# A change to a kernel

A Trainium2 kernel in Tile for eight cores. Each change is traced through the code before it is run; then its result is given, and at the end why.

## The inputs

From the reference program:

~~~python
kernel_name = 'mk_adj_preln_d2_adj_r2_e06740'
~~~

The reference program's inputs, by name, type and shape, before any split over the cores:

~~~text
x: bfloat16 [16, 512, 256]
adj: bfloat16 [16, 512, 512]
nodemask: bfloat16 [16, 512]
L0_gnn_Wq_w: bfloat16 [256, 256]
L0_gnn_Wq_b: bfloat16 [256]
L0_gnn_Wk_w: bfloat16 [256, 256]
L0_gnn_Wk_b: bfloat16 [256]
L0_gnn_Wv_w: bfloat16 [256, 256]
L0_gnn_Wv_b: bfloat16 [256]
L1_gnn_Wqk: bfloat16 [256, 512]
L1_gnn_Wv: bfloat16 [256, 256]
~~~

## The kernel

This version passes the check below.

~~~python
from contextlib import ExitStack
import concourse.bass as bass
from concourse import mybir
from concourse.libnrt import (
    PhysicalAddress,
    get_dma_mask_from_physical,
    logical_to_physical_core_id,
)
from concourse.masks import make_identity
BF = mybir.dt.bfloat16
F32 = mybir.dt.float32
ACT = mybir.ActivationFunctionType
ALU = mybir.AluOpType
AX = mybir.AxisListType
ENG = mybir.EngineType
NB = 2
N = 512
D = 256
T = 4
P = 128
PIECES = [
    [(0, 0, 128), (1, 0, 128), (2, 0, 128), (3, 0, 128)],
    [(0, 0, 128), (1, 0, 128), (2, 0, 128), (3, 0, 128)],
]
def input_shard_spec():
    ax = ("core_a", "core_b", "hbm")
    return {
        "x": (ax, None, None),
        "adj": (ax, None, None),
        "nodemask": (ax, None),
    }
def kernel(tc, ins, outs):
    nc = tc.nc
    out = outs[0]
    with (
        tc.sbuf_pool(name="const", bufs=1) as cp,
        tc.sbuf_pool(name="big", bufs=1) as bp,
        tc.sbuf_pool(name="work", bufs=2) as wp,
        tc.psum_pool(name="ptr", bufs=2) as ptr,
        tc.psum_pool(name="pmm", bufs=3) as pmm,
        tc.psum_pool(name="pv", bufs=1) as pv,
        tc.psum_pool(name="psm", bufs=1) as psm,
    ):
        nc.scalar.preload_act_table_set("natural_log_exp_and_others")
        xs, aT = [], []
        for b in range(NB):
            xs.append(bp.tile([P, T, D], BF, name=f"x{b}"))
            aT.append(bp.tile([P, T, N], BF, name=f"aT{b}"))
        wq = cp.tile([P, 2, D], BF, name="wq")
        wk = cp.tile([P, 2, D], BF, name="wk")
        wv = cp.tile([P, 2, D], BF, name="wv")
        wT = cp.tile([P, 4, D], BF, name="wT")
        g1 = cp.tile([P, 2, D], BF, name="g1")
        wv1 = cp.tile([P, 2, D], BF, name="wv1")
        bq = cp.tile([P, 2], BF, name="bq")
        bvb = cp.tile([P, D], BF, name="bvb")
        bvp = cp.tile([P, 2], BF, name="bvp")
        mask = cp.tile([P, NB, T], BF, name="mask")
        def load_x(b):
            nc.sync.dma_start(out=xs[b][:], in_=ins["x"][b].rearrange("(t p) d -> p t d", t=T))
        def load_adj(b):
            nc.sync.dma_start_transpose(out=aT[b][:], in_=ins["adj"][b])
        ones = cp.tile([P, P], BF, name="ones")
        nc.vector.memset(ones[:], 1.0)
        for hf in range(2):
            nc.sync.dma_start(out=xs[0][:, 2 * hf:2 * hf + 2], in_=ins["x"][0].rearrange("(t p) d -> p t d", t=T)[:, 2 * hf:2 * hf + 2])
        nc.sync.dma_start(out=wq[:], in_=ins["L0_gnn_Wq_w"][:, :].rearrange("(b p) d -> p b d", p=P))
        nc.sync.dma_start(out=wk[:], in_=ins["L0_gnn_Wk_w"][:, :].rearrange("(b p) d -> p b d", p=P))
        nc.sync.dma_start(out=wv[:], in_=ins["L0_gnn_Wv_w"][:, :].rearrange("(b p) d -> p b d", p=P))
        load_x(1)
        nc.sync.dma_start(out=wv1[:], in_=ins["L1_gnn_Wv"][:, :].rearrange("(p b) o -> p b o", b=2))
        load_adj(0)
        nc.sync.dma_start_transpose(out=wT[:], in_=ins["L1_gnn_Wqk"][:, :])
        load_adj(1)
        nc.gpsimd.dma_start(out=bq[:], in_=ins["L0_gnn_Wq_b"][:].rearrange("(b p) -> p b", p=P))
        nc.gpsimd.dma_start(out=bvp[:], in_=ins["L0_gnn_Wv_b"][:].rearrange("(b p) -> p b", p=P))
        nc.gpsimd.dma_start(out=bvb[:], in_=ins["L0_gnn_Wv_b"][:].unsqueeze(0).to_broadcast([P, D]))
        cmat = cp.tile([P, 2, D], BF, name="cmat")
        nc.vector.memset(cmat[:], -1.0 / D)
        ident = cp.tile([P, P], F32, name="ident")
        make_identity(nc, ident[:])
        for o in range(2):
            blk = cmat[:, o, o * P:(o + 1) * P]
            nc.gpsimd.affine_select(out=blk, in_=blk, compare_op=ALU.not_equal, fill=1.0 - 1.0 / D, base=0, pattern=[[-1, P]], channel_multiplier=1)
        mcol = cp.tile([P, 2], BF, name="mcol")
        nc.gpsimd.memset(mcol[:, 0:1], 1.0 / D)
        nc.gpsimd.memset(mcol[:, 1:2], -1.0 / D)
        nc.gpsimd.dma_start(out=mask[:], in_=ins["nodemask"][:, :].rearrange("b (t p) -> p b t", t=T))
        identb = cp.tile([P, P], BF, name="identb")
        make_identity(nc, identb[:])
        eps = cp.tile([P, 1], F32, name="eps")
        nc.vector.memset(eps[:], 1e-5)
        onesf = cp.tile([P, P], F32, name="onesf")
        nc.gpsimd.memset(onesf[:], 1.0)
        vs = [cp.tile([P, T, D + 2], BF, name=f"vs{b}") for b in range(NB)]
        for b in range(NB):
            nc.gpsimd.memset(vs[b][:, :, D:D + 1], 1.0)
        maskf = cp.tile([P, NB, T], F32, name="maskf")
        mscale = cp.tile([P, NB, T], F32, name="mscale")
        mine = [bp.tile([P, T, D], BF, name=f"mine{b}") for b in range(NB)]
        recv = [[bp.tile([P, 7, D], BF, name=f"recv{b}{c}") for c in range(len(PIECES[b]))] for b in range(NB)]
        def mine_t(b, t):
            return mine[b][:, t, :]
        G = cp.tile([P, 2, 2, P], BF, name="G")
        u = cp.tile([P, 4], F32, name="u")
        wvT = cp.tile([P, 2, D + 2], BF, name="wvT")
        def warm(n):
            pw = psm.tile([P, P], F32, tag="sm", name="pwarm")
            for _ in range(n):
                nc.tensor.matmul(pw[:], ones[:], ones[:])
        def prep0():
            pg = pmm.tile([P, 2, D], F32, tag="mm", name="pg")
            for a in range(2):
                for o in range(2):
                    nc.tensor.matmul(pg[:, a, :], wq[:, o, a::2], wk[:, o, :], start=o == 0, stop=o == 1)
            nc.scalar.copy(G[:], pg[:].rearrange("p a (k b) -> p a b k", b=2))
        def prepv():
            pw = pmm.tile([P, 2, D], F32, tag="mm", name="pw")
            for a in range(2):
                for o in range(2):
                    nc.tensor.matmul(pw[:, a, :], wv[:, o, a::2], cmat[:, o, :], start=o == 0, stop=o == 1)
            return pw
        def prepm(pw):
            pm = psm.tile([P, 6], F32, tag="sm", name="pwm")
            for a in range(2):
                for o in range(2):
                    nc.tensor.matmul(pm[:, a:a + 1], wv[:, o, a::2], mcol[:, 0:1], start=o == 0, stop=o == 1)
            for a in range(2):
                for o in range(2):
                    nc.tensor.matmul(pm[:, 2 + a:3 + a], wk[:, o, a::2], bq[:, o:o + 1], start=o == 0, stop=o == 1)
            for o in range(2):
                nc.tensor.matmul(pm[:, 4:6], bvp[:, o:o + 1].to_broadcast([P, P]), mcol[:], start=o == 0, stop=o == 1)
            nc.scalar.copy(wvT[:, :, :D], pw[:])
            nc.scalar.copy(u[:], pm[:, 2:])
            nc.scalar.copy(wvT[:, :, D], pm[:, :2])
        def prep1b():
            pg = pmm.tile([P, 2, D], F32, tag="mm", name="pg1")
            for a in range(2):
                for o in range(2):
                    nc.tensor.matmul(pg[:, a, :], wT[:, o, a::2], wT[:, 2 + o, :], start=o == 0, stop=o == 1)
            nc.scalar.copy(g1[:].rearrange("p a (c j) -> p a j c", c=2), pg[:].rearrange("p a (j c) -> p a j c", c=2))
        def tiles(shape, dt, name):
            return [bp.tile(shape, dt, name=f"{name}{b}") for b in range(NB)]
        hna = tiles([P, T, D], BF, "hna")
        hTa = tiles([P, N, 2], BF, "hTa")
        xb = tiles([P, T, D + 2], F32, "xb")
        yT = tiles([P, 2, N], BF, "yT")
        pr = tiles([P, T, N], BF, "pr")
        x1 = tiles([P, T, D], F32, "x1")
        x1c = [bp.tile([P, T, D], BF, name="x1c0"), bp.tile([P, T, D + 2], BF, name="x1c1")]
        mx1 = cp.tile([P, T], F32, name="mx1")
        xd = bp.tile([P, T, 2, P], BF, name="xd")
        hTb = [bp.tile([P, T, 2, P], BF, name="hTb0"), bp.tile([P, N, 2], BF, name="hTb1")]
        hm = tiles([P, T, D], BF, "hm")
        qs = tiles([P, T, D], F32, "qs")
        wl = tiles([P, T], F32, "wl")
        mv = tiles([P, T, 2], F32, "mv")
        rs = [[bp.tile([P, T], F32, name=f"rs{k}{b}") for b in range(NB)] for k in range(2)]
        ssq = tiles([P, T], F32, "ssq")
        neg = tiles([P, T], F32, "neg")
        mr = tiles([P, T], F32, "mr")
        msr = tiles([P, T], F32, "msr")
        for b in range(NB):
            nc.gpsimd.memset(xb[b][:, :, D:D + 1], 0.0)
        bvc = cp.tile([P, D], F32, name="bvc")
        def stats(b, ts):
            sts = []
            for t in ts:
                st = wp.tile([P, 6], F32, name="st", bufs=8)
                nc.vector.bn_stats(st[:], xs[b][:, t, :])
                sts.append(st)
            for t, st in zip(ts, sts):
                nc.vector.bn_aggr(mv[b][:, t, :], st[:])
        def rstd(b, t0, t1):
            nc.scalar.activation(rs[0][b][:, t0:t1], mv[b][:, t0:t1, 1], ACT.Ln, bias=eps[:])
            nc.scalar.activation(rs[0][b][:, t0:t1], rs[0][b][:, t0:t1], ACT.Exp, scale=-0.5)
        def norm(b, t):
            nc.vector.tensor_scalar(hna[b][:, t, :], xs[b][:, t, :], mv[b][:, t, 0:1], rs[0][b][:, t:t + 1], ALU.subtract, ALU.mult)
        exs = {}
        def trans(hn, half):
            ph = ptr.tile([P, 2 * P], F32, tag="tr", name="ph")
            for k in range(2):
                nc.tensor.transpose(ph[:, k * P:(k + 1) * P], hn[:, 2 * half + k, :D].bitcast(F32), ident[:])
            return ph
        def trans_all(hn):
            ph = ptr.tile([P, N], F32, tag="tr", name="ph")
            for t in range(T):
                nc.tensor.transpose(ph[:, t * P:(t + 1) * P], hn[:, t, :D].bitcast(F32), ident[:])
            return ph
        def relu(hT, ph, half, eng):
            dst = hT[:, half * 2 * P:(half + 1) * 2 * P, :] if half is not None else hT[:]
            dst = dst.rearrange("p n a -> p (n a)")
            if eng == "a":
                nc.scalar.activation(dst, ph[:].bitcast(BF), ACT.Relu)
            else:
                nc.vector.tensor_scalar(dst, ph[:].bitcast(BF), 0.0, 0.0, ALU.max, ALU.add)
        def negate(b):
            nc.gpsimd.tensor_scalar(neg[b][:], mv[b][:, :, 0], -1.0, 0.0, ALU.mult, ALU.add)
        def center_x(b):
            for t in range(T):
                nc.gpsimd.tensor_scalar(xb[b][:, t, :D], xs[b][:, t, :], neg[b][:, t:t + 1], 1.0, ALU.add, ALU.mult)
        def bias_center():
            nc.gpsimd.tensor_scalar(bvc[:], bvb[:], u[:, 3:4], 1.0, ALU.add, ALU.mult)
        def mean_x(b):
            nc.gpsimd.tensor_copy(xb[b][:, :, D + 1], mv[b][:, :, 0])
        def masks():
            nc.gpsimd.tensor_copy(maskf[:], mask[:])
            nc.gpsimd.tensor_scalar(mscale[:], mask[:], 1.0 / 16.0, 0.0, ALU.mult, ALU.add)
        def proj_y(b, bb):
            py = pmm.tile([P, N], F32, tag="mm", name="py")
            for a in range(2):
                nc.tensor.matmul(py[:], G[:, a, bb, :], hTa[b][:, :, a], start=a == 0, stop=a == 1)
            nc.scalar.activation(yT[b][:, bb, :], py[:], ACT.Identity, bias=u[:, bb:bb + 1])
        def proj_y_halves(b):
            for half in range(2):
                py = pmm.tile([P, 2, N // 2], F32, tag="mm", name=f"py{half}")
                cols = slice(half * N // 2, (half + 1) * N // 2)
                for bb in range(2):
                    for a in range(2):
                        nc.tensor.matmul(py[:, bb, :], G[:, a, bb, :], hTa[b][:, cols, a], start=a == 0, stop=a == 1)
                for bb in range(2):
                    nc.scalar.activation(yT[b][:, bb, cols], py[:, bb, :], ACT.Identity, bias=u[:, bb:bb + 1])
        def proj_v(b, half):
            pvv = pv.tile([P, 2, D], F32, tag=f"v2{half}", name="pvv")
            for k in range(2):
                t = half * 2 + k
                for a in range(2):
                    nc.tensor.matmul(pvv[:, k, :], hTa[b][:, t * P:(t + 1) * P, a], wvT[:, a, :D], start=a == 0, stop=a == 1)
            nc.vector.tensor_tensor(vs[b][:, half * 2:half * 2 + 2, :D], pvv[:], bvc[:].unsqueeze(1).to_broadcast([P, 2, D]), ALU.add)
        def proj_vm(b):
            pvm = psm.tile([P, T], F32, tag="sm", name="pvm")
            for t in range(T):
                for a in range(2):
                    nc.tensor.matmul(pvm[:, t:t + 1], hTa[b][:, t * P:(t + 1) * P, a], wvT[:, a, D:D + 1], start=a == 0, stop=a == 1)
            nc.scalar.activation(vs[b][:, :, D + 1], pvm[:], ACT.Identity, bias=u[:, 2:3])
        def score(b, s, c):
            if c == 0:
                exs[b, s] = wp.tile([P, 2, N], BF, name="ex")
            tk = 2 * s + c
            ps = pmm.tile([P, N], F32, tag="mm", name="ps")
            for a in range(2):
                nc.tensor.matmul(ps[:], hTa[b][:, tk * P:(tk + 1) * P, a], yT[b][:, a, :], start=a == 0, stop=a == 1)
            nc.scalar.activation(exs[b, s][:, c], ps[:], ACT.Exp)
        def weights(b, s):
            nc.vector.tensor_tensor(pr[b][:, 2 * s:2 * s + 2], exs[b, s][:], aT[b][:, 2 * s:2 * s + 2], ALU.mult)
        def attend(b, t, pool=pmm, tag="mm"):
            po = pool.tile([P, D + 2], F32, tag=tag, name="po")
            for tk in range(T):
                nc.tensor.matmul(po[:], pr[b][:, tk, t * P:(t + 1) * P], vs[b][:, tk, :], start=tk == 0, stop=tk == T - 1)
            return po
        def recip(po):
            rd = wp.tile([P, 1], F32, name="rd", bufs=6)
            nc.vector.reciprocal(rd[:], po[:, D:D + 1])
            return rd
        def parity(ap):
            return ap.rearrange("p (c j) -> p j c", c=2)
        def paired(ap):
            return ap.rearrange("p (j c) -> p j c", c=2)
        def residual0(t, po, prev):
            rd = recip(po)
            if prev:
                mean0(*prev)
            nc.vector.scalar_tensor_tensor(parity(x1c[0][:, t, :]), paired(po[:, :D]), rd[:], paired(xb[0][:, t, :D]), ALU.mult, ALU.add)
            return t, po, rd
        def mean0(t, po, rd):
            nc.vector.scalar_tensor_tensor(mx1[:, t:t + 1], po[:, D + 1:D + 2], rd[:], xb[0][:, t, D + 1:D + 2], ALU.mult, ALU.add)
        def restore0(t):
            nc.gpsimd.tensor_scalar(paired(x1[0][:, t, :]), parity(x1c[0][:, t, :]), mx1[:, t:t + 1], 1.0, ALU.add, ALU.mult)
        def residual(t, po, rd):
            nc.vector.scalar_tensor_tensor(x1c[1][:, t, :], po[:], rd[:], xb[1][:, t, :], ALU.mult, ALU.add)
        def restore(t):
            nc.gpsimd.tensor_scalar(x1[1][:, t, :], x1c[1][:, t, :D], x1c[1][:, t, D + 1:D + 2], 1.0, ALU.add, ALU.mult)
        def flip():
            nc.sync.dma_start_transpose(out=xd[:].rearrange("p t c n -> p (t c) n"), in_=x1c[0][:].rearrange("p t d -> p (t d)"))
        def relu_flip(half):
            nc.vector.tensor_scalar(hTb[0][:, 2 * half:2 * half + 2], xd[:, 2 * half:2 * half + 2], 0.0, 0.0, ALU.max, ALU.add)
        def hT1(b, t, a):
            return hTb[1][:, t * P:(t + 1) * P, a] if b else hTb[0][:, t, a, :]
        def square(b, t):
            sq = wp.tile([P, D], BF, name="sq")
            nc.scalar.activation(sq[:], x1c[b][:, t, :D], ACT.Square, accum_out=ssq[b][:, t:t + 1])
        def scales_act(b):
            r = rs[1][b]
            nc.scalar.activation(r[:], ssq[b][:], ACT.Ln, bias=eps[:], scale=1.0 / D)
            nc.scalar.activation(r[:], r[:], ACT.Exp, scale=-0.5)
        def scales_mul(b):
            nc.vector.tensor_tensor(mr[b][:], rs[1][b][:], maskf[:, b, :], ALU.mult)
            nc.gpsimd.tensor_tensor(msr[b][:], rs[1][b][:], mscale[:, b, :], ALU.mult)
        def masked(b, t):
            nc.vector.tensor_scalar(hm[b][:, t, :], x1c[b][:, t, :D], 0.0, mr[b][:, t:t + 1], ALU.max, ALU.mult)
        def proj_q(b, half):
            pq = pmm.tile([P, 2, D], F32, tag="mm", name="pq")
            for k in range(2):
                t = half * 2 + k
                for a in range(2):
                    nc.tensor.matmul(pq[:, k, :], hT1(b, t, a), g1[:, a, :], start=a == 0, stop=a == 1)
            dst = qs[b][:, half * 2:half * 2 + 2, :]
            if b:
                dst = dst.rearrange("p k (j c) -> p k c j", c=2)
                nc.scalar.copy(dst, pq[:].rearrange("p k (c j) -> p k c j", c=2))
            else:
                nc.scalar.copy(dst, pq[:])
        def agg(b, t, pool=pmm, tag="mm"):
            pa = pool.tile([P, D], F32, tag=tag, name="pagg")
            for tj in range(T):
                nc.tensor.matmul(pa[:], aT[b][:, tj, t * P:(t + 1) * P], hm[b][:, tj, :], start=tj == 0, stop=tj == T - 1)
            return pa
        def weigh(b, t, pa):
            junk = wp.tile([P, D], BF, name="junk")
            nc.vector.scalar_tensor_tensor(junk[:], qs[b][:, t, :], msr[b][:, t:t + 1], pa[:], ALU.mult, ALU.mult, accum_out=wl[b][:, t:t + 1])
        def proj_v2(b, half):
            pvh = pv.tile([P, 2, D], F32, tag=f"v2{half}", name="pvh")
            for k in range(2):
                t = 2 * half + k
                for a in range(2):
                    nc.tensor.matmul(pvh[:, k, :], hT1(b, t, a), wv1[:, a, :], start=a == 0, stop=a == 1)
            return [pvh[:, 0, :], pvh[:, 1, :]]
        def soft_max(b):
            mx = wp.tile([P, 1], BF, name="mx")
            nc.vector.tensor_reduce(mx[:], wl[b][:], AX.X, ALU.max)
            return mx
        def soft_bcast(mx):
            pm = psm.tile([P, P], F32, tag="sm", name="pm")
            nc.tensor.matmul(pm[:], mx[:].to_broadcast([P, P]), identb[:])
            return pm
        def soft1(b, pm):
            gm = wp.tile([P, 1], F32, name="gm")
            nc.vector.tensor_reduce(gm[:], pm[:], AX.X, ALU.max, negate=True)
            es = wp.tile([P, T], F32, name="es")
            sm = wp.tile([P, 1], F32, name="sm1")
            nc.scalar.activation(es[:], wl[b][:], ACT.Exp, bias=gm[:], accum_out=sm[:])
            return es, sm
        def soft_total(sm):
            pt = psm.tile([P, 1], F32, tag="sm", name="ptot")
            nc.tensor.matmul(pt[:], onesf[:], sm[:])
            return pt
        def soft_inv(pt):
            ri = wp.tile([P, 1], F32, name="ri")
            nc.vector.reciprocal(ri[:], pt[:])
            return ri
        def soft_scale(es, ri):
            nc.vector.tensor_scalar(es[:], es[:], ri[:], 0.0, ALU.mult, ALU.add)
        def final(b, v2, es, t):
            nc.vector.scalar_tensor_tensor(mine_t(b, t), v2[t], es[:, t:t + 1], x1[b][:, t, :], ALU.mult, ALU.add)
        def ship(cc, sems, b, own1):
            for arm in tc.SwitchCoreId([ENG.Pool, ENG.SP], n=256):
                rank = arm.logical % 8
                base = arm.logical - rank
                zero = logical_to_physical_core_id(base, arm.node_id_4)
                if rank:
                    pa = PhysicalAddress.from_phys(zero, node_id=arm.node_id_4)
                    for c, (t, lo, hi) in enumerate(PIECES[b]):
                        cc.remote_dma(
                            recv[b][c][lo:hi, rank - 1], mine[b][lo:hi, t], remote_sem=sems[c], pid=pa.pnc, routing_id=pa.rid,
                            dma_engine_mask=get_dma_mask_from_physical(arm.pa.phys, zero),
                        )
                else:
                    total = 0
                    for r in range(1, 8):
                        src = logical_to_physical_core_id(base + r, arm.node_id_4)
                        total += bin(get_dma_mask_from_physical(src, zero)).count("1")
                    cc.wait_entry_barrier(synchronizes=[recv[b][c][lo:hi] for c, (t, lo, hi) in enumerate(PIECES[b])])
                    dst = out[:, :, :].rearrange("(r b) (t p) d -> b p r t d", b=NB, t=T)[b]
                    def own(h):
                        nc.sync.dma_start(out=dst[:, 0, 2 * h:2 * h + 2], in_=mine[b][:, 2 * h:2 * h + 2])
                    for c, (t, lo, hi) in enumerate(PIECES[b]):
                        if c == 0:
                            own(0)
                        if c == own1:
                            own(1)
                        got = recv[b][c][lo:hi]
                        cc.wait_inc(sems[c], total, acquire=[got])
                        nc.sync.dma_start(out=dst[lo:hi, 1:, t], in_=got)
        with ExitStack() as stack:
            stack.enter_context(tc.manual_schedule(engines={ENG.PE, ENG.Activation, ENG.DVE, ENG.Pool}))
            warm(31)
            stats(0, (0, 1))
            rstd(0, 0, 2)
            stats(0, (2, 3))
            rstd(0, 2, 4)
            prep0()
            norm(0, 0)
            norm(0, 1)
            ph = trans(hna[0], 0)
            norm(0, 2)
            norm(0, 3)
            sts = [wp.tile([P, 6], F32, name=f"sx{t}") for t in range(T)]
            nc.vector.bn_stats(sts[0][:], xs[1][:, 0, :])
            relu(hTa[0], ph, 0, "a")
            pw = prepv()
            ph = trans(hna[0], 1)
            prepm(pw)
            negate(0)
            center_x(0)
            bias_center()
            relu(hTa[0], ph, 1, "v")
            for t in (1, 2, 3):
                nc.vector.bn_stats(sts[t][:], xs[1][:, t, :])
            for t in range(T):
                nc.vector.bn_aggr(mv[1][:, t, :], sts[t][:])
            proj_y_halves(0)
            negate(1)
            rstd(1, 0, T)
            proj_v(0, 0)
            for t in (2, 3):
                norm(1, t)
            proj_v(0, 1)
            for t in (0, 1):
                nc.gpsimd.tensor_scalar(hna[1][:, t, :], xs[1][:, t, :], neg[1][:, t:t + 1], rs[0][1][:, t:t + 1], ALU.add, ALU.mult)
            mean_x(0)
            masks()
            score(0, 0, 0)
            score(0, 0, 1)
            weights(0, 0)
            score(0, 1, 0)
            score(0, 1, 1)
            weights(0, 1)
            proj_vm(0)
            ph = trans_all(hna[1])
            relu(hTa[1], ph, None, "a")
            prep1b()
            center_x(1)
            mean_x(1)
            prev = None
            for t in range(T):
                po = attend(0, t)
                prev = residual0(t, po, prev)
                if t:
                    restore0(t - 1)
            flip()
            mean0(*prev)
            restore0(3)
            for t in range(3):
                square(0, t)
            proj_y(1, 0)
            square(0, 3)
            proj_y(1, 1)
            proj_v(1, 0)
            proj_v(1, 1)
            proj_vm(1)
            scales_act(0)
            scales_mul(0)
            cc = stack.enter_context(tc.collective(
                replica_groups=[list(range(8))],
                shared_outs=[recv[b][c][lo:hi] for b in range(NB) for c, (t, lo, hi) in enumerate(PIECES[b])],
                sems=sum(map(len, PIECES)),
            ))
            for half in range(2):
                for t in (2 * half, 2 * half + 1):
                    masked(0, t)
                if half == 0:
                    relu_flip(0)
                    relu_flip(1)
            for s in range(2):
                score(1, s, 0)
                score(1, s, 1)
                weights(1, s)
            for half in range(2):
                proj_q(0, half)
            for t in range(T):
                pa = agg(0, t)
                weigh(0, t, pa)
            po0 = attend(1, 0)
            po1 = attend(1, 1)
            rd0 = recip(po0)
            mx = soft_max(0)
            residual(0, po0, rd0)
            restore(0)
            pm = soft_bcast(mx)
            rd1 = recip(po1)
            es0, sm0 = soft1(0, pm)
            nc.gpsimd.tensor_tensor(es0[:], es0[:], rs[1][0][:], ALU.mult)
            square(1, 0)
            residual(1, po1, rd1)
            restore(1)
            square(1, 1)
            po2 = attend(1, 2)
            po3 = attend(1, 3, ptr, "tr")
            rd2 = recip(po2)
            residual(2, po2, rd2)
            square(1, 2)
            pt = soft_total(sm0)
            rd3 = recip(po3)
            ri = soft_inv(pt)
            residual(3, po3, rd3)
            v20 = proj_v2(0, 0)
            ph = trans(x1c[1], 0)
            v20 += proj_v2(0, 1)
            nc.gpsimd.tensor_scalar(es0[:], es0[:], ri[:], 1.0, ALU.mult, ALU.mult)
            square(1, 3)
            scales_act(1)
            final(0, v20, es0, 0)
            relu(hTb[1], ph, 0, "v")
            ph = trans(x1c[1], 1)
            relu(hTb[1], ph, 1, "v")
            nc.vector.tensor_tensor(mr[1][:], rs[1][1][:], maskf[:, 1, :], ALU.mult)
            for t in range(2):
                masked(1, t)
            for t in (2, 3):
                nc.scalar.activation(hm[1][:, t, :], x1c[1][:, t, :D], ACT.Relu, scale=mr[1][:, t:t + 1])
            nc.vector.tensor_tensor(msr[1][:], rs[1][1][:], mscale[:, 1, :], ALU.mult)
            final(0, v20, es0, 1)
            final(0, v20, es0, 2)
            final(0, v20, es0, 3)
            for half in range(2):
                proj_q(1, half)
            for t in range(T):
                pa = agg(1, t, ptr, "tr") if t % 2 else agg(1, t)
                weigh(1, t, pa)
            v21 = proj_v2(1, 0)
            pm = soft_bcast(soft_max(1))
            ship(cc, cc.sems[:len(PIECES[0])], 0, 1)
            restore(2)
            restore(3)
            v21 += proj_v2(1, 1)
            vr = [wp.tile([P, D], F32, name=f"vr{t}") for t in range(2)]
            for t in range(2):
                nc.scalar.mul(vr[t][:], v21[t], rs[1][1][:, t:t + 1])
            es1, sm1 = soft1(1, pm)
            pt = soft_total(sm1)
            esr = wp.tile([P, T], F32, name="esr")
            nc.vector.tensor_tensor(esr[:], es1[:], rs[1][1][:], ALU.mult)
            sv = [wp.tile([P, D], F32, name=f"sv{t}") for t in range(T)]
            for t in range(T):
                if t < 2:
                    nc.scalar.mul(sv[t][:], vr[t][:], es1[:, t:t + 1])
                else:
                    nc.scalar.mul(sv[t][:], v21[t], esr[:, t:t + 1])
            ri = soft_inv(pt)
            for t in range(T):
                nc.vector.scalar_tensor_tensor(mine_t(1, t), sv[t][:], ri[:], x1[1][:, t, :], ALU.mult, ALU.add)
            ship(cc, cc.sems[len(PIECES[0]):], 1, 0)
~~~

## The check

Each version is built for the chip and then run in the instruction-level simulator with its race detector on. The run must end, and the outputs must be finite and agree with the reference within bounds. A version can fail by a data race, a semaphore race, a deadlock, NaN or inf, wrong values, a read of memory that it has not written, or a refusal by the build. The simulator fills memory that was never written with NaN and refuses most reads of bytes that still belong to an earlier tile. Tile gives a tile its slot at its first write; tiles of one tag take their slots in the order in which the code first writes them, while other ready work may be reordered; a deadlock over slots is found when the kernel is built.

## Change 1, to the kernel above

~~~diff
--- before.py
+++ after.py
@@ -120,7 +120,7 @@
                 for o in range(2):
                     nc.tensor.matmul(pw[:, a, :], wv[:, o, a::2], cmat[:, o, :], start=o == 0, stop=o == 1)
             return pw
-        def prepm(pw):
+        def prepm():
             pm = psm.tile([P, 6], F32, tag="sm", name="pwm")
             for a in range(2):
                 for o in range(2):
@@ -130,9 +130,11 @@
                     nc.tensor.matmul(pm[:, 2 + a:3 + a], wk[:, o, a::2], bq[:, o:o + 1], start=o == 0, stop=o == 1)
             for o in range(2):
                 nc.tensor.matmul(pm[:, 4:6], bvp[:, o:o + 1].to_broadcast([P, P]), mcol[:], start=o == 0, stop=o == 1)
-            nc.scalar.copy(wvT[:, :, :D], pw[:])
+            return pm
+        def evac_v(pw, pm):
             nc.scalar.copy(u[:], pm[:, 2:])
             nc.scalar.copy(wvT[:, :, D], pm[:, :2])
+            nc.scalar.copy(wvT[:, :, :D], pw[:])
         def prep1b():
             pg = pmm.tile([P, 2, D], F32, tag="mm", name="pg1")
             for a in range(2):
@@ -212,14 +214,14 @@
                 nc.tensor.matmul(py[:], G[:, a, bb, :], hTa[b][:, :, a], start=a == 0, stop=a == 1)
             nc.scalar.activation(yT[b][:, bb, :], py[:], ACT.Identity, bias=u[:, bb:bb + 1])
         def proj_y_halves(b):
+            py = [pmm.tile([P, N], F32, tag="mm", name=f"py{bb}") for bb in range(2)]
             for half in range(2):
-                py = pmm.tile([P, 2, N // 2], F32, tag="mm", name=f"py{half}")
                 cols = slice(half * N // 2, (half + 1) * N // 2)
                 for bb in range(2):
                     for a in range(2):
-                        nc.tensor.matmul(py[:, bb, :], G[:, a, bb, :], hTa[b][:, cols, a], start=a == 0, stop=a == 1)
-                for bb in range(2):
-                    nc.scalar.activation(yT[b][:, bb, cols], py[:, bb, :], ACT.Identity, bias=u[:, bb:bb + 1])
+                        nc.tensor.matmul(py[bb][:, cols], G[:, a, bb, :], hTa[b][:, cols, a], start=a == 0, stop=a == 1)
+            nc.scalar.activation(yT[b][:, 0, :], py[0][:], ACT.Identity, bias=u[:, 0:1])
+            nc.vector.tensor_scalar(yT[b][:, 1, :], py[1][:], u[:, 1:2], 0.0, ALU.add, ALU.add)
         def proj_v(b, half):
             pvv = pv.tile([P, 2, D], F32, tag=f"v2{half}", name="pvv")
             for k in range(2):
@@ -389,11 +391,12 @@
             relu(hTa[0], ph, 0, "a")
             pw = prepv()
             ph = trans(hna[0], 1)
-            prepm(pw)
+            pm = prepm()
             negate(0)
             center_x(0)
             bias_center()
-            relu(hTa[0], ph, 1, "v")
+            relu(hTa[0], ph, 1, "a")
+            evac_v(pw, pm)
             for t in (1, 2, 3):
                 nc.vector.bn_stats(sts[t][:], xs[1][:, t, :])
             for t in range(T):
~~~

### Trace

1. The hunks, in order.
   - `prepm(pw)` becomes `prepm()`. It still fills `pm` (pool `psm`, tag `sm`, [128, 6] F32) and now returns it.
   - The copies to `wvT[:, :, :D]`, `u` and `wvT[:, :, D]` move into `evac_v(pw, pm)`, with `u` first and the wide copy last.
   - `proj_y_halves` takes two `mm` tiles [128, 512] F32, one per `bb`, in place of one per `half`. It evacuates `py[0]` on ScalarE and `py[1]` on VectorE into `yT[b]`.
   - In the main sequence `pm = prepm()` stands where `prepm(pw)` stood. `relu(hTa[0], ph, 1, ...)` moves from VectorE to ScalarE, and `evac_v(pw, pm)` comes after `bias_center()` and that relu.

2. Tag `sm`, one slot. `pwarm` comes first, then `pwm`. The next `sm` tile is `pvm` in `proj_vm(0)`, after the scores. `evac_v` holds the last readers of `pwm`, `nc.scalar.copy(u[:], pm[:, 2:])` and `nc.scalar.copy(wvT[:, :, D], pm[:, :2])`, and both precede `proj_vm(0)` in the code. TensorE can therefore wait for them without a cycle. The later name `pm = soft_bcast(mx)` rebinds the variable long after use. This place closes.

3. Tag `mm`, three slots. The order of first writes is `pg` (slot 0), `pw` (slot 1), `py0` (slot 2), `py1` (slot 0 again). `pg` is released by `nc.scalar.copy(G[:], ...)` in `prep0()`, well before. The next tile, `ps` of `score(0, 0, 0)`, takes the slot of `pw`, whose reader `nc.scalar.copy(wvT[:, :, :D], pw[:])` precedes it. Does holding two `py` tiles at once exhaust the tag? Two plus `pw` make three, which is exactly `bufs=3`, and the PE does not wait on a later reader.

4. PSUM space. `ptr` has 2 banks, `pmm` 3, `pv` 2 (tags `v20`, `v21`) and `psm` 1, so 8 of 8. Each `py` tile is 512 × 4 = 2048 bytes, one bank, as the old [P, 2, 256] tile was. Nothing grows.

5. Accumulation bits in `py[bb]`.
   - For half 0, bb 0: a=0 starts on columns 0:256 and a=1 adds. For half 0, bb 1 the same happens in the other bank.
   - For half 1, bb 0: a=0 starts on columns 256:512 of the first bank.
   - The Trainium skill's PSUM page says that a starting matmul clears the bits of the whole bank but not its data. Columns 0:256 are already complete with both terms and receive no further matmul, so the clear costs nothing. The half 1 group then sums its own two terms.
   - The last starting group has no group open beside it in its bank, so the values are right.

6. Operands of the new evacuations. `nc.vector.tensor_scalar(yT[b][:, 1, :], py[1][:], u[:, 1:2], 0.0, ALU.add, ALU.add)` has one PSUM tensor, one [P, 1] SBUF scalar and a BF output in SBUF. VectorE may read PSUM, and F32 to BF on output is what `relu` and `proj_v` already do. Adding u and then 0 equals Identity with bias u. ScalarE reads `py[0]` while VectorE reads `py[1]`, which are different banks, so no collision arises. Both halves of `yT[0]` are written before `score(0, 0, 0)` reads them.

7. `relu(hTa[0], ph, 1, "a")` takes the ScalarE branch, as half 0 does, with `ph[:].bitcast(BF)` of 512 elements into `hTa[0][:, 256:512, :]`, also 512 elements. The consumer `proj_y_halves(0)` follows. Legal, and the same result.

8. Who writes `wvT` before its first read? `proj_v(0, 0)` reads `wvT[:, a, :D]` after `evac_v`. `proj_vm(0)` reads `wvT[:, a, D:D + 1]`, later still. Both close on the call `evac_v(pw, pm)`, which stands before `proj_y_halves(0)`.

9. Who writes `u` before its first read? The readers are `bias_center` (`u[:, 3:4]`), `proj_y_halves` and `proj_y` (`u[:, bb:bb + 1]` and the new `u[:, 1:2]`), and `proj_vm` (`u[:, 2:3]`). The sole writer is `nc.scalar.copy(u[:], pm[:, 2:])`. The changed sequence is:
   `pm = prepm()`
   `negate(0)`
   `center_x(0)`
   `bias_center()`
   `relu(hTa[0], ph, 1, "a")`
   `evac_v(pw, pm)`
   The read `nc.gpsimd.tensor_scalar(bvc[:], bvb[:], u[:, 3:4], 1.0, ALU.add, ALU.mult)` is therefore traced before the only write. Earlier the copy stood inside `prepm(pw)`, ahead of `bias_center()`.

10. Could dependency tracking still make Pool wait for the copy? Dependences come from the access history in code order: at `bias_center()` the history of `u` holds no write, so no read-after-write edge exists. The later copy is seen as a write after that read, which makes ScalarE wait for Pool instead. Waiting the other way is excluded by that same edge. Could `u` hold anything earlier? `u = cp.tile([P, 4], F32, name="u")` has no memset, and no other line stores to it. A tile gets its slot at its first write, so at this read `u` does not even have a placed slot with contents of its own.

11. Is the fault a deadlock? ScalarE waits for Pool's `bias_center`, while Pool waits only for `bvb`, which comes from a DMA, and for its own earlier work, `negate(0)` and `center_x(0)`. These need `mv[0]` and `xs[0]`. There is no cycle. Is it a race? The read and the write are ordered by the write-after-read edge, so nothing is unordered.

12. What would follow if the read went through? `u[:, 3:4]` would be the NaN fill, `bvc` would be NaN in all 256 columns, and `proj_v(0, 0)` would add it into `vs[0]`, then into `po`, `x1c[0]` and the outputs. The unwritten read comes ahead of that NaN, so it names the fault first.

13. Weighing. The slot orders, bank use, accumulation groups, the engine moves and `wvT` all close. One fault remains, certain on every schedule because it is fixed by code order: `bias_center()` reads `u[:, 3:4]` before `evac_v` has written `u`. The forecast is a read of never-written memory, with NaN spreading from `bvc` as the less likely label.

Verdict before the run: it reads memory that it has not written, or goes out of bounds (chance of passing: 2 in 100).

### Result

The version read memory that it had not written, or went out of bounds.

~~~text
concourse.bass_interp.WorkerFailure: Worker process crashed during simulation: 1 (exit code 1), 2 (exit code 1), 3 (exit code 1), 4 (exit code 1), 5 (exit code 1), 6 (exit code 1), 7 (exit code 1), 8 (exit code 1)
Worker 1 raised RuntimeError: Attempt to read data for sbuf tensor u_188 (id: 42) accessed memory that's uninitialized
(The other workers' errors are in this exception's `raised`, and on stderr.)
~~~

## Trying a fix

Step 9 found this fault. The uninitialized sbuf tensor `u_188` is `u`, whose unwritten column is read in `bias_center()`. The repair has to put that call after `evac_v(pw, pm)`; moving the call keeps the new ScalarE order, relu before the evacuations.

~~~diff
--- before.py
+++ after.py
@@ -395,7 +395,7 @@
             negate(0)
             center_x(0)
-            bias_center()
             relu(hTa[0], ph, 1, "a")
             evac_v(pw, pm)
+            bias_center()
             for t in (1, 2, 3):
                 nc.vector.bn_stats(sts[t][:], xs[1][:, t, :])
~~~

The copy to `u` now precedes every read of it in code order, so Pool waits for ScalarE. `bvc` is still written before `proj_v(0, 0)` reads it. No cycle arises: `evac_v` needs only TensorE results. The `mm` tag holds `pw`, `py0` and `py1` in three slots, and `ps` follows after `pw` is released. A second fault hidden by the crash is the remaining risk, and a small one. Chance of passing: 93 in 100.

The patched version passed the check.

The pass confirms that ordering the copy to `u` before `bias_center()` cures the fault; the patched version was not run on a chip. Pool's own order is unchanged, since the calls passed over run on ScalarE. The cause's "has to put that call after `evac_v(pw, pm)`" is too strong: only the copy to `u` need come first, so splitting that copy off would also serve.

## Why change 1 failed

The rule that decides the case is that a read gets no wait for a write traced later. It comes from Tile's access-history tracking; the run confirms only that the bytes were unwritten. In the passing kernel the copy inside `prepm(pw)` protected `bias_center()`.

A chip would be harmed too: Pool would add leftover SBUF bytes to `bvb`, and the error would reach `vs` for both batches.

The trace in hindsight. Steps 9 and 10 decided it. Step 10 has one false clause: "`u` does not even have a placed slot with contents of its own". The failure was a simulated read of a placed SBUF tensor with uninitialized bytes. Step 6 is wrong about `relu`: it reads `ph[:].bitcast(BF)`, so it converts BF to BF, and of the two only `proj_v` already takes F32 from PSUM to BF; its conclusion stands. The recounts hold: 8 PSUM banks, 3 `mm` slots, 2048 bytes per `py` tile, 512 elements in the second relu. The first result bears out step 11's finding of no deadlock, since the build finished and simulation reached the read. The patched version keeps the other edits, and its pass clears the two-tile `proj_y_halves`, its VectorE evacuation and the ScalarE relu together under this check, though none was tested alone.

To carry over. When a write to a tile moves later in the code, as when a helper is split, or a read moves earlier, list every reader that needs the written values and confirm that the write still precedes each of them in code order, including readers on other engines such as Pool.
